# A change to a kernel

A Trainium2 kernel in raw Bass for eight cores. Each change is traced through the code before it is run; then its result is given, and at the end why.

## The inputs

From the reference program:

~~~python
kernel_name = 'mk_vit_tower_d1_tok_img256_r4_ca8fe8'
~~~

The reference program's inputs, by name, type and shape, before any split over the cores:

~~~text
x: float32 [16, 1, 224, 224]
L0_tok_W: float32 [64, 64]
L0_tok_b: float32 [64]
L0_attn_Wk: float32 [64, 64]
L0_attn_Wq: float32 [64, 64]
L0_attn_Wv: float32 [64, 64]
L0_attn_Wlr: float32 [64, 1]
L0_attn_blr: float32 [1]
L0_attn_Ws: float32 [2, 64, 64]
L0_attn_bs: float32 [2, 64]
L0_ffn_ln1_w: float32 [64]
L0_ffn_ln2_w: float32 [64]
L0_ffn_wq: float32 [64, 64]
L0_ffn_wk: float32 [32, 64]
L0_ffn_wv: float32 [32, 64]
L0_ffn_wo: float32 [64, 64]
L0_ffn_router_w: float32 [8, 64]
L0_ffn_w1: float32 [8, 170, 64]
L0_ffn_w2: float32 [8, 64, 170]
L0_ffn_w3: float32 [8, 170, 64]
~~~

## The kernel

This version passes the check below. Parts that the changes do not touch are left out, as marked.

~~~python
from contextlib import ExitStack
import numpy as np
import concourse.bass as bass
from concourse import mybir
F32 = mybir.dt.float32
F32R = mybir.dt.float32r
BF16 = mybir.dt.bfloat16
ALU = mybir.AluOpType
ACT = mybir.ActivationFunctionType
AX = mybir.AxisListType
IMAGES = 16
CORES = 8
OWN = IMAGES // CORES
SIDE = 28
TOK = SIDE * SIDE
TP = 112
NT = TOK // TP
D = 64
PATCH = 8
NH, NKV, HD = 4, 2, 16
QK = (NH + NKV) * HD
NE, HID = 8, 170
PAIRS = NE // 2
# ... lines 24 to 26 left out
PAIR_W = 2 * MAIN + TAIL_W
CHUNKS = [(0, 4), (4, 7)]
HALF = IMAGES * TOK // 2
WIDE = 512
# ... lines 31 to 34 left out
BANK = 512
def key_chunks(qt):
    keys, n = (qt + 1) * TP, -(-(qt + 1) * TP // BANK)
    return [(k * keys // n, (k + 1) * keys // n) for k in range(n)]
FILLS = sum(len(key_chunks(qt)) for qt in range(NT)) * NH
LEAST = 256
# ... lines 41 to 43 left out
Q_ROWS = 128
C_ID = 0
# ... lines 46 to 52 left out
C_PAIR = C_SELL + 3 * 128
C_DEN = C_PAIR + PAIRS * 128
# ... lines 55 to 57 left out
C_MAXROW = C_LOW32 + 1
C_RANK = C_MAXROW + NH
C_ALL = C_RANK + NT * NE
# ... lines 61 to 63 left out
def shape_constants():
# ... lines 65 to 67 left out
    for out in range(3):
        for r in range(128):
            part, d = (r % 64) // 16, r % 16
# ... lines 71 to 76 left out
            c[e, C_PAIR + p * 128 + r] = 1
            c[32 + e, C_PAIR + p * 128 + r] = 1
    for r in range(128):
        c[32 * (r // 32) + HD, C_DEN + r] = 1
    c[:, C_FOLD:C_FOLD + 64] = np.concatenate([np.eye(64), np.eye(64)])
    c[64:, C_LOW64] = -1
    c[32:64, C_LOW32] = -1
    for h in range(NH):
        c[64 + h, C_MAXROW + h] = -1
    c[:, C_RANK:C_RANK + NT * NE] = np.tile(np.arange(NE, 0, -1), NT)
    c[:, C_HALF:C_HALF + NT] = -0.5
    c[:64, C_MEAN:C_MEAN + 64] = 1 / D
    c[64:, C_MEAN + 64:C_MEAN + 128] = 1 / D
    for f in range(1, D):
        c[f, C_LESS0 + f] = 1
        c[0, C_LESS0 + f] = -1
    inv = 1.0 / 10000.0 ** (np.arange(0, HD, 2, dtype=np.float32) / HD)
    freqs = np.outer(np.arange(TOK, dtype=np.float32), inv)
# ... lines 95 to 108 left out
def vit_block(nc, A):
    ctx = ExitStack()
    with ctx:
# ... lines 112 to 115 left out
        con = sb("con", [128, C_ALL])
# ... lines 117 to 119 left out
        idb = sb("idb", [TP, TP], BF16)
        maskb = sb("maskb", [TP, TP], BF16)
        ident = con[:, C_ID:C_ID + 128]
# ... lines 123 to 142 left out
        wo = sb("wo", [128, D])
# ... lines 144 to 154 left out
        rows = [TP, NT, D]
        st = each("st", [TP, 8, NT])
        st2 = sb("st2", [TP, 8, NT])
        kx = each("kx", [Q_ROWS, NKV, TOK], F32R)
        v1 = each("v1", [TP, NT, NKV, 32])
        mx = each("mx", [TP, NT, 32])
        mx2 = each("mx2", [TP, NT - 4, NH])
# ... lines 162 to 167 left out
        wide = lambda name: first(name, [128, WIDE])
# ... lines 169 to 180 left out
        si1, t1, y1 = [[wide(f"{n}_{k}") for k in range(2)] for n in ("si1", "t1", "y1")]
# ... lines 182 to 189 left out
        qx = each("qx", [Q_ROWS, NH, TOK], F32R)
        pv = sb("pv", [128, TOK])
        yn = sb("yn", [128, TOK])
# ... lines 193 to 211 left out
        pt = sb("pt", [128, 2, NH, TOK])
# ... lines 213 to 217 left out
        P = ctx.enter_context(nc.psum_tensor("P", [128, 8, BANK], F32))
        B_GRAD, B_VAR, B_Z1, B_KMV, B_Z2, B_DA, B_DZ2, B_XS = range(8)
        B_DZ1 = B_VAR
        flat = P[:, :, :].rearrange("p b n -> p (b n)")
        def tiles(b):
            return P[0:TP, b, 0:NT * D].rearrange("p (t f) -> p t f", f=D)
        def tok_cols(c):
            t0, t1 = CHUNKS[c]
            return slice(t0 * TP, t1 * TP)
        def width(c):
            return (CHUNKS[c][1] - CHUNKS[c][0]) * TP
        def in_turn(order, **stages):
            for name in order:
                next(stages[name], None)
            for stage in stages.values():
                for _ in stage:
                    pass
# ... lines 235 to 245 stand in the diff
            **{f"patch_in{k}": f"sync: part {k} of all images' patches has landed" for k in range(PATCH_LOADS)},
            "later_loaded": "each of LATER_LOADS has landed",
            "pool_set": "Pool: one memset done (Pool's own order)",
            "first_set": "Pool: the memsets that the first stage reads are done",
            "set_done": "Pool: the remaining memsets are done",
            "dve_steps": "DVE: one step of a chain of dependent DVE instructions done",
# ... lines 252 to 301 left out
            "recall_silu1": "ACT: its silu",
            "a1_ready": "DVE: layer 1's output",
            "recall2_ps": "PE: layer 2's pre-activation",
            "recall_silu2": "ACT: its silu",
            "recalled": "DVE: layer 2's output",
            "recalled_ps": "PE: the same turned to token rows",
# ... lines 308 to 317 stand in the diff
            "pv_ps": "PE: a piece's weighted values and sums",
            "pv_saved": "ACT: a chunk of them in SBUF",
            "den_ps": "PE: each head's sum on all its rows",
            "den_log": "ACT: ln of the sum",
            "rden_ready": "ACT: 1 / sum",
            "yn_ready": "DVE: attention output of a chunk",
# ... lines 324 to 354 left out
        S = {name: sem(name) for name in signals}
# ... lines 356 to 365 left out
        in_prepare = {
# ... lines 367 to 374 left out
            "v_high": "ACT: a key head's values, product of the high parts",
            "v_saved": "DVE: the values",
            "spread0_ps": "PE: chunk 0 of two heads' rows",
            "spread1_ps": "PE: chunk 1 of two heads' rows",
            "rows0_ready": "chunk 0 of those rows in SBUF",
# ... lines 380 to 395 stand in the diff
        def spread_rows(eng, copy, i, o, c):
            dst, first, b = kx[i] if o == 2 else qx[i], 0 if o == 2 else 2 * o, spread_bank(i, o) + c
            eng.wait_ge(SP[i][f"spread{c}_ps"], o + 1)
            copy(dst[0:64, first, tok_cols(c)], P[0:64, b, 0:width(c)])
            copy(dst[0:64, first + 1, tok_cols(c)],
                 P[64:128, b, 0:width(c)]).then_inc(SP[i][f"rows{c}_ready"], 1)
# ... lines 402 to 405 left out
        for k in range(2 * PAIRS):
            part = slice(k * PAIR_W, (k + 1) * PAIR_W)
# ... lines 408 to 415 left out
        def _(sp):
# ... lines 417 to 426 left out
            for i in range(OWN):
                for c, (t0, t1) in enumerate(CHUNKS):
                    sp.wait_ge(S["out_ready"], 2 * i + c + 1)
                    sp.dma_start(A["out"][:, i * NT + t0:i * NT + t1, :], x2[i][:, t0:t1, :]).then_inc(S["out_sent"], 16)
            sp.wait_ge(S["out_sent"], 16 * 2 * OWN)
        @block.gpsimd
        def _(pool):
# ... lines 434 to 452 left out
            def slope1(g):
                w, k = GROUP_W[g], g % 2
                pool.wait_ge(S["t1_ready"], g + 1)
                nc.gpsimd.tensor_tensor(prod1[:, 0:w], t1[k][:, 0:w], si1[k][:, 0:w],
                                        ALU.mult).then_inc(S["pool_steps"], 1)
# ... lines 458 to 469 left out
            def recall():
                yield
            def memory(i):
                yield
            def prepare(i):
                if i:
                    pool.wait_ge(SM[0]["xd_ready"], 1)
                    pool.wait_ge(SM[1]["xd_ready"], 1)
                    for k in range(OWN):
                        nc.gpsimd.memset(qx[k][64:, :, :].bitcast(F32), 0.0).then_inc(S["qx_zero"], 1)
                    pool.wait_ge(S["qx_zero"], OWN)
                    for k in range(OWN):
                        scale = st[k][:, 3, :].unsqueeze(2).broadcast_to(rows)
# ... lines 483 to 506 stand in the diff
            def route(i):
                yield
            def spread(i):
                yield
            def finish(i):
                yield
            def experts(j):
                for n in range(27):
                    if n % 3 == 2 and n > 2:
                        g = n // 3 - 1
                        c, p = g // PAIRS, g % PAIRS
                        w, cols = width(c), tok_cols(c)
                        if p == 0:
                            yield
                            continue
                        if (j, c, p) == LAST_GROUP:
                            yield
                            continue
                        pool.wait_ge(S["z_ready"], 8 * j + g + 1)
                        before = zz[:, 0, 0:w] if p == 1 else zacc[:, cols]
                        ins = nc.gpsimd.tensor_tensor(zacc[:, cols], before, zz[:, g % 2, 0:w], ALU.add)
                        ins.then_inc(S["z_added"], 2 if p == 1 else 1)
                        pool.wait_ge(S["z_added"], 8 * j + g + 1)
                    yield
            second_pass(recall, memory, prepare, maxima, shift, scores, after, route, spread, experts, finish)
        @block.tensor
        def _(pe):
            mm = nc.tensor.matmul
# ... lines 535 to 549 left out
            def tiled(b, lhs, rhs, ready):
                for t in range(NT):
                    last = mm(P[0:TP, b, t * D:(t + 1) * D], lhs(t), rhs, start=True, stop=True)
                last.then_inc(ready, 1)
# ... lines 554 to 567 left out
            def variances(g):
# ... lines 569 to 573 left out
                product(4 + g % 4, con[:, C_MEAN:C_MEAN + 128], hsq[g % 2][:, 0:GROUP_W[g]], g).then_inc(S["var_ps"], 1)
# ... lines 575 to 667 left out
            mm(P[:, 0, 0:D], wq_t[:], nws[0:D, 0, 0:D], start=True, stop=True).then_inc(S["wz_ps"], 1)
            weights_split = S["weights_split"]
            def recall():
                pe.wait_ge(S["wz_pair_ready"], 1)
                for c in range(2):
                    mm(P[:, 4 + c, 0:width(c)], wz_pair[:], xt[:, tok_cols(c)], start=True, stop=True).then_inc(S["recall1_ps"], 1)
                pe.wait_ge(S["w1_pair_ready"], 1)
                for c in range(2):
                    pe.wait_ge(S["a1_ready"], c + 1)
                    mm(P[:, 6 + c, 0:width(c)], w1_pair[:], recall_t[:, tok_cols(c)], start=True,
                       stop=True).then_inc(S["recall2_ps"], 1)
                for c, (t0, t1) in enumerate(CHUNKS):
                    pe.wait_ge(S["recalled"], c + 1)
                    for t in range(t0, t1):
                        last = nc.tensor.transpose(P[0:TP, 4 + c, (t - t0) * 128:(t - t0 + 1) * 128],
                                                   recall_t[:, t * TP:(t + 1) * TP], ident)
                    last.then_inc(S["recalled_ps"], 1)
                yield
            def turned(src):
                return lambda t: src[:, t, :, :].rearrange("p a f -> p (a f)")
            def memory(i):
                yield
            def prepare(i):
# ... lines 691 to 711 left out
                for o in range(3):
                    for c in range(2):
# ... lines 714 to 717 left out
                            pe.wait_ge(S["v_saved"], 1)
                        if o == 2:
                            pe.wait_ge(S[f"rows{c}_ready"], 1)
                        bank = spread_bank(i, o) + c
                        mm(P[:, bank, 0:width(c)], sel[0:QK, o, :], qkh[i][:, tok_cols(c)], start=True, stop=False)
# ... lines 723 to 818 stand in the diff
                for t in range(NT):
                    last = mm(P[0:TP, b, t * 2 * NE:(t + 1) * 2 * NE], xm[i][:, t * TP:(t + 1) * TP], wr[:],
                              start=True, stop=True)
                last.then_inc(S["logit_ps"], 1)
                yield
            def spread(i):
                pe.wait_ge(S["wt_ready"], i + 1)
                transposes(lambda t: wt[:, t, :], 40, SPREAD_BANK[i], S["wt_ps"])
                yield
            def experts(j):
                def up(n):
                    c, p, k = n // 12, n // 3 % 4, n % 3
                    m = TAIL_W if k == 2 else MAIN
                    for b, ready, freed in ((2, "h1_ps", "silu_done"), (4, "h3_ps", "hh_ready")):
                        if n >= 2:
                            pe.wait_ge(S[freed], 24 * j + n - 1)
                        elif n == 0 and b == 2 and not j:
                            pe.wait_ge(S["exp_done"], 22 * OWN)
# ... lines 837 to 849 left out
                def down(g):
# ... lines 851 to 854 left out
                    else:
                        pe.wait_ge(S["wts_ready"], 2 * j + 2)
                        pe.wait_ge(S["den_log"], 2 * OWN)
# ... lines 858 to 862 left out
                    elif not j:
                        pe.wait_ge(S["den_log"], 2 * OWN)
# ... lines 865 to 877 left out
            def finish(j):
# ... lines 879 to 897 left out
        def _(act):
            copy = lambda out, in_: nc.scalar.activation(out, in_, ACT.Copy)
            def evacuate(dst, rows, b, ps, ready, i, per, n, S=S):
                for c in range(2):
                    act.wait_ge(S[ps], i * per + n + c)
                    copy(dst[0:rows, tok_cols(c)], P[0:rows, b + c, 0:width(c)]).then_inc(S[ready], 1)
            nc.scalar.preload_act_table_set("natural_log_exp_and_others")
            def own_saved(i):
                act.wait_ge(S["own_ps"], i + 1)
                copy(h_of[i], tiles(OWN_BANK[i])).then_inc(S["own_saved"], 1)
            def curve(dst, bank, func, bias, scale, w):
                return nc.scalar.activation(dst[:, 0:w], P[:, bank, 0:w], func, bias=bias, scale=scale)
            def rows_saved(dst, first, w, n, skip=0):
# ... lines 911 to 913 left out
                copy(dst[:, 0:m, first + skip:first + D], src[:, :, skip:]).then_inc(S["xs_saved"], 1)
# ... lines 915 to 917 left out
            def high_part(n):
# ... lines 919 to 921 left out
                nc.scalar.activation(high, raw, ACT.Copy, scale=lnw[:, ln:ln + 1]).then_inc(S["high_parts"], 1)
# ... lines 923 to 925 left out
            for g in range(GROUPS):
# ... lines 927 to 932 left out
                curve(logv[g % 2], 4 + g % 4, ACT.Ln, eps_ln[:], 1.0, w).then_inc(S["log_ready"], 1)
                act.wait_ge(S["log_ready"], g + 1)
                nc.scalar.activation(rs1[g % 2][:, 0:w], logv[g % 2][:, 0:w], ACT.Exp, scale=-0.5).then_inc(S["rs1_ready"], 1)
# ... lines 936 to 938 left out
            for g in range(GROUPS):
# ... lines 940 to 944 left out
                curve(t1[k], B_Z1, ACT.Tanh, half_bias[:, 0:1], 0.5, w).then_inc(S["t1_ready"], 1)
# ... lines 946 to 951 left out
                nc.scalar.activation(alr_rows[:, t:t + 2 * w // CHUNK], logits, ACT.Tanh, bias=half_bias[:, 2:3],
                                     scale=0.5).then_inc(S["alr_ready"], 1)
# ... lines 954 to 956 left out
                if g == 0:
                    act.wait_ge(S["xt_ps"], 1)
                    copy(xt[:, tok_cols(0)], P[:, XT_BANK, 0:width(0)]).then_inc(S["xt_saved"], 1)
                rows_saved(xs_rows[k], D, w, 2 * g + 2)
            def recall():
                for layer, (bank, given, done) in enumerate(((4, "recall1_ps", "recall_silu1"), (6, "recall2_ps", "recall_silu2"))):
                    for c in range(2):
                        act.wait_ge(S[given], c + 1)
                        nc.scalar.activation(silu_t[:, tok_cols(c)], P[:, bank + c, 0:width(c)], ACT.Silu,
                                             bias=nws[:, layer, D:D + 1]).then_inc(S[done], 1)
                yield
            def memory(i):
                S = SM[i]
                if not i:
                    nc.scalar.preload_act_table_set("natural_log_exp_and_others")
                act.wait_ge(S["xc_ready"], 1)
                nc.scalar.activation(sq[i][:], xc[i][:], ACT.Square).then_inc(S["square_pre"], 1)
                yield
                yield
                act.wait_ge(S["var_pre"], 1)
                nc.scalar.activation(st[i][:, 3:5, :], st[i][:, 1:3, :], ACT.Ln).then_inc(S["log_pre"], 1)
                act.wait_ge(S["log_pre"], 1)
                nc.scalar.activation(st[i][:, 3:5, :], st[i][:, 3:5, :], ACT.Exp, scale=-0.5).then_inc(S["rstd_pre"], 1)
                yield
            def prepare(i):
                evacuate(xh[i], 128, 4 * i, "xd_ps", "xh_ready", 0, 2, 1, SP[i])
                yield
                for c in range(2):
                    act.wait_ge(SP[i]["rope_done"], c + 1)
                    copy(qkh[i][:, tok_cols(c)], qk[i][:, tok_cols(c)]).then_inc(SP[i]["qkh_ready"], 1)
                    yield
                act.wait_ge(SP[i]["qk_ps"], 3)
                v = P[0:TP, 4 * i + 2, 0:2 * NT * NV].rearrange("p (t k g d) -> p t k g d", k=2, g=NKV, d=HD)
                for g in range(NKV):
                    copy(v1[i][:, :, g, 0:HD], v[:, :, 0, g, :]).then_inc(SP[i]["v_high"], 1)
                yield
                for o in range(3):
# ... lines 994 to 1036 stand in the diff
                evacuate(xmh, 128, AFTER_BANK[i], "xd2_ps", "xmh_ready", i, 2, 1)
                yield
                act.wait_ge(S["logit_read"], i + 1)
                nc.scalar.activation(rt[:, 1, :, :], rt[:, 0, :, :], ACT.Exp).then_inc(S["exp_r"], 1)
                yield
            def spread(i):
                evacuate(wth, 40, SPREAD_BANK[i], "wt_ps", "wth_ready", i, 2, 1)
                yield
            def finish(i):
                yield
            def experts(j):
                for n in range(26):
# ... lines 1049 to 1056 left out
                    if n % 3 == 1 and n > 1:
# ... lines 1058 to 1062 left out
                        copy(bw[:, g % 2, 0:w], P[:, 7, 0:w]).then_inc(S["bw_saved"], 1)
# ... lines 1064 to 1066 left out
        def _(dve):
# ... lines 1068 to 1114 left out
            for g in range(GROUPS):
# ... lines 1116 to 1120 left out
                V.scalar_tensor_tensor(x1f[:, cols_of(g)], P[:, g % 4, 0:GROUP_W[g]], bias_tok[:],
                                       rs1[g % 2][:, 0:GROUP_W[g]], ALU.add, ALU.mult).then_inc(S["x1f_ready"], 1)
            for i in range(OWN):
                dve.wait_ge(S["own_rstd"], i + 1)
                V.tensor_tensor(x1_of[i], own_mid[i][:], over_tiles(st[i][:, 3, :]), ALU.mult).then_inc(S["own_ready"], 1)
# ... lines 1126 to 1130 left out
            V.tensor_copy(maskb[:], con[0:TP, C_MASK:C_MASK + TP]).then_inc(S["masks_ready"], 1)
            def before_first(g):
# ... lines 1133 to 1137 left out
                V.scalar_tensor_tensor(dz1f[:, 0:w], y1[g % 2][:, 0:w], 1.0, dsum[:, 0:w], ALU.add,
                                       ALU.mult).then_inc(S["dz1_ready"], 1)
            def weighted_rows(g, bank, first, n):
# ... lines 1141 to 1147 left out
                V.scalar_tensor_tensor(dz_rows[:, 0:m, first:first + D], rates, 1.0, src, ALU.add,
                                       ALU.mult).then_inc(S["dz_saved"], 1)
            for g in range(GROUPS):
# ... lines 1151 to 1159 left out
                V.scalar_tensor_tensor(u2[:, 0:w], t2[:, 0:w], -1.0, si2[:, 0:w], ALU.add,
                                       ALU.mult).then_inc(S["step2"], 1)
# ... lines 1162 to 1169 left out
                V.tensor_tensor(dz2f[:, 0:w], u2[:, 0:w], error[:, 0:w], ALU.mult).then_inc(S["dz2_ready"], 1)
                if g == 0:
                    dve.wait_ge(S["xt_ps"], 2)
                    V.tensor_copy(xt[:, tok_cols(1)], P[:, XT_BANK + 1, 0:width(1)]).then_inc(S["xt_saved"], 1)
# ... lines 1174 to 1198 left out
            def twice(dup, src, stats, ready, at=3):
                V.tensor_tensor(dup[:], src.unsqueeze(2).broadcast_to([TP, NT, 2, D]),
                                stats[:, at, :].unsqueeze(2).unsqueeze(3).broadcast_to([TP, NT, 2, D]),
                                ALU.mult).then_inc(ready, 1)
# ... lines 1203 to 1213 left out
            def recall():
                for c in range(2):
                    cols = tok_cols(c)
                    dve.wait_ge(S["query_ps"], c + 1)
                    dve.wait_ge(S["recall_silu1"], c + 1)
                    V.tensor_tensor(recall_t[:, cols], silu_t[:, cols], P[:, QUERY_BANK[c], 0:width(c)],
                                    ALU.add).then_inc(S["a1_ready"], 1)
                for c in range(2):
                    cols = tok_cols(c)
                    dve.wait_ge(S["recall_silu2"], c + 1)
                    V.tensor_tensor(recall_t[:, cols], recall_t[:, cols], silu_t[:, cols], ALU.add).then_inc(S["recalled"], 1)
                yield
            def memory(i):
# ... lines 1227 to 1232 left out
                V.scalar_tensor_tensor(xc[i][:], over_tiles(stats[:, 0, :]), -1.0 / D, h2[i][:], ALU.mult, ALU.add).then_inc(S["xc_ready"], 1)
# ... lines 1234 to 1243 left out
            def prepare(i):
                low_parts(xs[i], xh[i], C_LOW64, 4 * i, "xh_ready", "xs_ready", 0, SP[i])
                yield
                for c in range(2):
                    cols, b = tok_cols(c), qk_bank(i, c)
                    dve.wait_ge(SP[i]["qk_ps"], c + 1)
                    V.tensor_tensor(qk[i][:, cols], P[0:QK, b, 0:width(c)], rope[:, 0, cols], ALU.mult)
                    V.tensor_tensor(qk_sin[i][:, cols], P[0:QK, b + 1, 0:width(c)], rope[:, 1, cols],
                                    ALU.mult).then_inc(SP[i]["rope_read"], 1)
                    dve.wait_ge(SP[i]["rope_read"], c + 1)
                    V.tensor_tensor(qk[i][:, cols], qk[i][:, cols], qk_sin[i][:, cols], ALU.add).then_inc(SP[i]["rope_done"], 1)
                    yield
                for c in range(2):
                    cols = tok_cols(c)
                    dve.wait_ge(SP[i]["qkh_ready"], c + 1)
                    V.tensor_tensor(qkl[i][:, cols], qk[i][:, cols], qkh[i][:, cols].bitcast(F32),
                                    ALU.subtract).then_inc(SP[i]["qkl_ready"], 1)
                dve.wait_ge(SP[i]["qk_ps"], 3)
                v = P[0:TP, 4 * i + 2, 0:2 * NT * NV].rearrange("p (t k g d) -> p t k g d", k=2, g=NKV, d=HD)
                dve.wait_ge(SP[i]["v_high"], NKV)
                for g in range(NKV):
                    last = V.tensor_tensor(v1[i][:, :, g, 0:HD], v1[i][:, :, g, 0:HD], v[:, :, 1, g, :], ALU.add)
                last.then_inc(SP[i]["v_saved"], 1)
                yield
                for o in range(3):
# ... lines 1269 to 1307 stand in the diff
                yield
                variance(x2[i][:], False, S["var_post"], link, st2, sq2[:])
                V.tensor_tensor(h2[i][:], h2[i][:], x2[i][:], ALU.add).then_inc(S["rest_ready"], 1)
                yield
                dve.wait_ge(S["rstd_post"], i + 1)
                twice(xd2, x2[i][:], st2, S["xd2_ready"])
                assert post.n == D_AFTER, post.n
                yield
            def route(i):
# ... lines 1317 to 1354 left out
            def spread(i):
                low_parts(wts[i], wth, C_LOW32, SPREAD_BANK[i], "wth_ready", "wts_ready", i)
                yield
            def experts(j):
                for n in range(27):
                    m = n - 1
                    if 0 <= m < 24:
# ... lines 1362 to 1368 left out
                        V.tensor_tensor(hh[0:r, g % 2, m % 3, 0:w], su[0:r, m % 2, 0:w],
                                        P[0:r, 4 + m % 2, 0:w], ALU.mult).then_inc(S["hh_ready"], 1)
                    if n % 3 == 2 and n > 2:
# ... lines 1372 to 1377 left out
                        V.tensor_tensor(zz[:, g % 2, 0:w], bw[:, g % 2, 0:w], P[:, 6, 0:w],
                                        ALU.mult).then_inc(S["z_ready"], 1)
                    yield
            def finish(j):
                for c, (t0, t1) in enumerate(CHUNKS):
                    dve.wait_ge(S["rest_ready"], j + 1)
                    dve.wait_ge(S["fold_ps"], 2 * j + c + 1)
                    folded = P[0:TP, 2:2 + t1 - t0, 0:D] if (j, c) == LAST_GROUP[:2] else P[0:TP, c, 0:(t1 - t0) * D].rearrange("p (t f) -> p t f", f=D)
                    V.tensor_tensor(x2[j][:, t0:t1, :], h2[j][:, t0:t1, :], folded, ALU.add).then_inc(S["out_ready"], 1)
                    yield
            second_pass(recall, memory, prepare, maxima, shift, scores, after, route, spread, experts, finish)
LOAD_FROM = [0, 1, 3, 6, 9, GROUPS]
# ... lines 1390 to 1409 stand in the diff
    n = SIDE
    patches = x.reshape(IMAGES, n, PATCH, n, PATCH).transpose(2, 4, 0, 1, 3).reshape(D, IMAGES * TOK)
    halves = np.concatenate([patches[:, :HALF], patches[:, HALF:]], 0)
    twice = lambda a: np.concatenate([a, a], 0)
    col = lambda a: a.reshape(1, -1)
# ... lines 1415 to 1436 left out
    wo = zero(128, D)
    for h in range(NH):
        wo[32 * h:32 * h + HD] = L0_ffn_wo[:, h * HD:(h + 1) * HD].T
    con, rope = shape_constants()
# ... lines 1441 to 1465 left out
~~~

## The check

Each version is built for the chip and then run in the instruction-level simulator with its race detector on. The run must end, and the outputs must be finite and agree with the reference within bounds. A version can fail by a data race, a semaphore race, a deadlock, NaN or inf, wrong values, a read of memory that it has not written, or a refusal by the build. The simulator fills memory that was never written with NaN and refuses most reads of bytes that still belong to an earlier tile.

## Change 1, to the kernel above

~~~diff
--- before.py
+++ after.py
@@ -235,11 +235,9 @@
         def fold_out(end, c, t):
             return P[0:TP, 2 + t, 0:D] if end else P[0:TP, c, t * D:(t + 1) * D]
         def second_pass(recall, memory, prepare, maxima, shift, scores, after, route, spread, experts, finish):
-            in_turn(MEMORY_TURN, o=recall(), m=memory(0), n=memory(1), p=prepare(0), q=prepare(1), x=maxima(0))
-            in_turn(SCORE_TURN, u=shift(0), s=scores(0), x=maxima(1), t=shift(1))
-            in_turn(SCORE_TURN2, s=scores(1), a=after(0), r=route(0), w=spread(0))
-            in_turn(EXPERT_TURN, e=experts(0), a=after(1), r=route(1), v=spread(1))
-            in_turn(EXPERT_TURN2, e=experts(1), f=finish(0), g=finish(1))
+            in_turn(MEMORY_TURN, o=recall(), m=memory(0), n=memory(1), p=prepare(0), q=prepare(1))
+            in_turn(SECOND_TURN, x=maxima(), u=shift(), s=scores(), a=after(0), b=after(1), r=route(0), k=route(1),
+                    w=spread(0), v=spread(1), e=experts(0), g=experts(1), f=finish(0), h=finish(1))
         signals = {
             "loaded": "each of FIRST_LOADS has landed",
             "own_in": "the patch weights and this core's own patches have landed",
@@ -308,10 +306,10 @@
             "qx_zero": "Pool: rows below the queries zeroed, then the normalised inputs x2",
             "smax_ps": "PE: one block of masked scores",
             "smax_read": "DVE: its row maximum",
-            "max_ready": "DVE: all row maxima of an image",
+            "max_ready": "DVE: the row maxima of an image's chunk 1, over both parts of the keys",
             "mxt_ps": "PE: a chunk's maxima as rows",
-            "mrow_act": "ACT: one head's maxima row, chunk 0",
-            "mrow_dve": "DVE: one head's maxima row, chunk 1",
+            "mrow_act": "ACT: a chunk's maxima row of one of heads 0 and 1",
+            "mrow_dve": "DVE: a chunk's maxima row of one of heads 2 and 3",
             "st_ps": "PE: two heads' shifted scores, keys on partitions",
             "exp_done": "ACT: their exponentials",
             "diag_done": "Pool: future keys of a diagonal block zeroed",
@@ -380,16 +378,15 @@
             "rows1_ready": "chunk 1 of those rows in SBUF",
         }
         SP = [{name: sem(f"{name}_{i}") for name in in_prepare} for i in range(OWN)]
-        RING = [[0, 1, 2, 3], [4, 5]]
+        WO_BANK = [7, 0]
         AFTER_BANK = [4, 0]
-        DEN_BANK = [4, 6]
         def qk_bank(i, c):
             return 4 * i + (0 if c else 2)
         def spread_bank(i, o):
             return 4 * i + (2 if o == 1 else 0)
         OWN_FROM = 4
         OWN_BANK = [4 + (OWN_FROM + 2 + i) % 4 for i in range(OWN)]
-        SHIFT_BANK = [6, 4]
+        CHUNK_BANK = [6, 7]
         SPREAD_BANK = [4, 0]
         XT_BANK = B_GRAD
         QUERY_BANK = [B_Z1, B_KMV]
@@ -483,24 +480,25 @@
                         nc.gpsimd.tensor_tensor(x2[k][:], xc[k][:], scale, ALU.mult).then_inc(S["qx_zero"], 1)
                     pool.wait_ge(S["qx_zero"], 2 * OWN)
                 yield
-            def maxima(i):
-                yield
-            def shift(i):
-                yield
-            def scores(i):
-                for n, (kb, q0, q1) in enumerate(PIECES):
-                    if n:
-                        yield
+            def maxima():
+                yield
+            def shift():
+                yield
+            def scores():
+                diagonals = 0
+                for n, (i, c, kb, q0, q1) in enumerate(PIECES):
                     if q0 == kb * TP:
                         for hp in range(2):
-                            pool.wait_ge(S["exp_done"], i * 22 + 2 * n + hp + 1)
-                            d = pt[0:TP, kb % 2, 2 * hp:2 * hp + 2, kb * TP:(kb + 1) * TP]
+                            pool.wait_ge(S["exp_done"], 2 * n + hp + 1)
+                            d = pt[0:TP, n % 2, 2 * hp:2 * hp + 2, kb * TP:(kb + 1) * TP]
                             nc.gpsimd.affine_select(out=d, in_=d, compare_op=ALU.is_ge, fill=0.0, base=0,
                                                     pattern=[[0, 2], [1, TP]], channel_multiplier=-1
                                                     ).then_inc(S["diag_done"], 1)
                     yield
+                    if last_of_chunk(n):
+                        yield
             def after(i):
-                for k in range(2):
+                for k in range(3):
                     yield
                 rstd(st2, S["var_post"], S["rstd_post"], i + 1)
                 yield
@@ -723,96 +721,101 @@
                         mm(P[:, bank, 0:width(c)], sel[0:QK, 3 + o, :], qkl[i][:, tok_cols(c)], start=False,
                            stop=True).then_inc(S[f"spread{c}_ps"], 1)
                     yield
-            def maxima(i):
+            def maxima():
                 pe.wait_ge(S["qx_zero"], 2 * OWN)
                 pe.wait_ge(S["masks_ready"], 1)
-                pe.wait_ge(SP[i]["rows0_ready"], 3)
-                pe.wait_ge(SP[i]["rows1_ready"], 3)
-                ring, f = RING[i], 0
-                for qt in range(NT):
-                    for h in range(NH):
-                        for k0, k1 in key_chunks(qt):
-                            if f >= len(ring):
-                                pe.wait_ge(S["smax_read"], FILLS * i + f + 1 - len(ring))
-                            wide = max(k1 - k0, LEAST)
-                            diag = max(k0, qt * TP)
-                            o = ring[f % len(ring)] * BANK - k0
-                            last = mm(flat[0:TP, o + k0:o + k0 + wide], qx[i][:, h, qt * TP:(qt + 1) * TP],
-                                      kx[i][:, h // 2, k0:k0 + wide], start=True, stop=diag >= k1)
-                            if diag < k1:
-                                last = mm(flat[0:TP, o + diag:o + k1], idb[:],
-                                          maskb[:, diag - qt * TP:k1 - qt * TP], start=False, stop=True)
-                            last.then_inc(S["smax_ps"], 1)
-                            f += 1
-                            yield
-            def shift(i):
-                pe.wait_ge(S["max_ready"], i + 1)
-                if not i:
-                    for c in range(2):
-                        pe.wait_ge(SP[1][f"rows{c}_ready"], 3)
-                for c, (t0, t1) in enumerate(CHUNKS):
-                    for t in range(t0, t1):
-                        last = mm(P[64:96, SHIFT_BANK[i] + c, (t - t0) * TP:(t - t0 + 1) * TP], mx[i][:, t, :],
-                                  ident[0:TP, 0:TP], start=True, stop=True)
-                    last.then_inc(S["mxt_ps"], 1)
-                yield
-            def scores(i):
-                if i:
-                    pe.wait_ge(S["exp_done"], 22)
+                f = 0
+                for i in range(OWN):
+                    pe.wait_ge(SP[i]["rows0_ready"], 3)
+                    pe.wait_ge(SP[i]["rows1_ready"], 3)
+                    for qt in range(NT):
+                        for h in range(NH):
+                            for k0, k1 in key_chunks(qt):
+                                if f == FIRST_FILLS:
+                                    pe.wait_ge(SP[1]["rows0_ready"], 3)
+                                    pe.wait_ge(SP[1]["rows1_ready"], 3)
+                                if fill_again(f):
+                                    pe.wait_ge(S["smax_read"], fill_again(f))
+                                wide = max(k1 - k0, LEAST)
+                                diag = max(k0, qt * TP)
+                                o = fill_bank(f) * BANK - k0
+                                last = mm(flat[0:TP, o + k0:o + k0 + wide], qx[i][:, h, qt * TP:(qt + 1) * TP],
+                                          kx[i][:, h // 2, k0:k0 + wide], start=True, stop=diag >= k1)
+                                if diag < k1:
+                                    last = mm(flat[0:TP, o + diag:o + k1], idb[:],
+                                              maskb[:, diag - qt * TP:k1 - qt * TP], start=False, stop=True)
+                                last.then_inc(S["smax_ps"], 1)
+                                f += 1
+                                yield
+            def shift():
+                for i in range(OWN):
+                    for c, (t0, t1) in enumerate(CHUNKS):
+                        if c == 0:
+                            pe.wait_ge(S["smax_read"], FILLS * i + FIRST_FILLS)
+                        else:
+                            pe.wait_ge(S["max_ready"], i + 1)
+                        if i == 0:
+                            pe.wait_ge(S["recall_silu2"], 2)
+                            for k in range(2):
+                                pe.wait_ge(SP[1][f"rows{k}_ready"], 3)
+                        else:
+                            pe.wait_ge(S["den_log"], c + 1)
+                        if i and c:
+                            pe.wait_ge(S["wo_used"], 1)
+                        for t in range(t0, t1):
+                            last = mm(P[64:96, CHUNK_BANK[c], (t - t0) * TP:(t - t0 + 1) * TP], mx[i][:, t, :],
+                                      ident[0:TP, 0:TP], start=True, stop=True)
+                        last.then_inc(S["mxt_ps"], 1)
+                        yield
+            def scores():
                 def weights(n):
-                    kb, q0, q1 = PIECES[n]
+                    i, c, kb, q0, q1 = PIECES[n]
                     for hp in range(2):
                         m = 2 * n + hp
-                        if n == 0:
-                            pe.wait_ge(S["mrow_act"], 4 * i + 2 * hp + 2)
-                            pe.wait_ge(S["mrow_dve"], 4 * i + 2 * hp + 2)
+                        if first_of_chunk(n):
+                            pe.wait_ge(S[("mrow_act", "mrow_dve")[hp]], 2 * (2 * i + c) + 2)
                         if m >= 2:
-                            pe.wait_ge(S["exp_done"], 22 * i + m - 1)
+                            pe.wait_ge(S["exp_done"], m - 1)
                         for j in range(2):
                             first_q = min(q0, q1 - LEAST)
                             last = mm(P[0:TP, (m % 2) * 2 + j, 0:q1 - first_q], kx[i][:, hp, kb * TP:(kb + 1) * TP],
                                       qx[i][:, 2 * hp + j, first_q:q1], start=True, stop=True)
                         last.then_inc(S["st_ps"], 1)
-                def values(n):
-                    kb, q0, q1 = PIECES[n]
-                    pe.wait_ge(S["exp_done"], 22 * i + 2 * n + 2)
+                def values(n, diagonals):
+                    i, c, kb, q0, q1 = PIECES[n]
+                    pe.wait_ge(S["exp_done"], 2 * n + 2)
                     if q0 == kb * TP:
-                        pe.wait_ge(S["diag_done"], 14 * i + 2 * kb + 2)
-                    c = q0 >= 448
+                        pe.wait_ge(S["diag_done"], 2 * diagonals)
                     for h in range(NH):
-                        last = mm(P[32 * h:32 * h + 32, 6 + c, q0 - 448 * c:q1 - 448 * c], v1[i][:, kb, h // 2, :],
-                                  pt[0:TP, kb % 2, h, q0:q1], start=(kb == 0), stop=(kb == (6 if c else 3)))
+                        last = mm(P[32 * h:32 * h + 32, CHUNK_BANK[c], q0 - 448 * c:q1 - 448 * c], v1[i][:, kb, h // 2, :],
+                                  pt[0:TP, n % 2, h, q0:q1], start=(kb == 0), stop=last_of_chunk(n))
                     last.then_inc(S["pv_ps"], 1)
-                weights(0)
-                yield
-                if i:
-                    pe.wait_ge(S["pv_saved"], 2)
-                else:
-                    pe.wait_ge(S["recall_silu2"], 2)
-                for n in range(1, len(PIECES) + 1):
-                    if n < len(PIECES):
-                        weights(n)
-                    yield
-                    values(n - 1)
-                    yield
+                diagonals = 0
+                for n, (i, c, kb, q0, q1) in enumerate(PIECES):
+                    weights(n)
+                    if not first_of_chunk(n):
+                        values(n - 1, diagonals)
+                    diagonals += q0 == kb * TP
+                    yield
+                    if last_of_chunk(n):
+                        values(n, diagonals)
+                        yield
             def after(i):
-                b = AFTER_BANK[i]
-                if not i:
-                    pe.wait_ge(S["mrow_act"], 4 * OWN)
-                    pe.wait_ge(S["mrow_dve"], 4 * OWN)
-                pe.wait_ge(S["pv_saved"], 2 * i + 2)
                 for c in range(2):
-                    mm(P[:, DEN_BANK[i] + c, 0:width(c)], con[:, C_DEN:C_DEN + 128], pv[:, tok_cols(c)], start=True,
+                    pe.wait_ge(S["pv_saved"], 2 * i + c + 1)
+                    mm(P[:, CHUNK_BANK[c], 0:width(c)], con[:, C_DEN:C_DEN + 128], pv[:, tok_cols(c)], start=True,
                        stop=True).then_inc(S["den_ps"], 1)
-                yield
+                    yield
                 pe.wait_ge(S["yn_ready"], 2 * i + 2)
                 if i:
                     pe.wait_ge(S["wts_ready"], 2)
-                tiled(b, lambda t: yn[:, t * TP:(t + 1) * TP], wo[:], S["wo_ps"])
+                tiled(WO_BANK[i], lambda t: yn[:, t * TP:(t + 1) * TP], wo[:], S["wo_ps"])
                 yield
             def route(i):
                 b = AFTER_BANK[i]
                 pe.wait_ge(S["xd2_ready"], i + 1)
+                if not i:
+                    pe.wait_ge(S["smax_read"], FILLS * OWN)
                 transposes(turned(xd2), 128, b, S["xd2_ps"])
                 yield
                 pe.wait_ge(S["xm_ready"], 2 * i + 2)
@@ -994,43 +997,44 @@
                     for c in ((0, 1) if i else (0,)):
                         spread_rows(act, copy, i, o, c)
                     yield
-            def maxima(i):
-                yield
-            def shift(i):
-                act.wait_ge(S["mxt_ps"], 2 * i + 1)
-                for h in range(NH):
-                    nc.scalar.activation(qx[i][64:96, h, tok_cols(0)], P[64:96, SHIFT_BANK[i], 0:width(0)], ACT.Copy,
-                                         scale=con[64:96, C_MAXROW + h:C_MAXROW + h + 1]
-                                         ).then_inc(S["mrow_act"], 1)
-                yield
-            def scores(i):
-                for n, (kb, q0, q1) in enumerate(PIECES):
+            def maxima():
+                yield
+            def shift():
+                for n in range(2 * OWN):
+                    i, c = n // 2, n % 2
+                    act.wait_ge(S["mxt_ps"], n + 1)
+                    for h in range(2):
+                        nc.scalar.activation(qx[i][64:96, h, tok_cols(c)], P[64:96, CHUNK_BANK[c], 0:width(c)], ACT.Copy,
+                                             scale=con[64:96, C_MAXROW + h:C_MAXROW + h + 1]
+                                             ).then_inc(S["mrow_act"], 1)
+                    yield
+            def scores():
+                for n, (i, c, kb, q0, q1) in enumerate(PIECES):
                     unread = max(0, q0 - (q1 - LEAST))
-                    if n:
-                        yield
-                    if kb >= 2:
-                        act.wait_ge(S["pv_ps"], 11 * i + first_piece(kb - 1))
+                    if n >= 2:
+                        act.wait_ge(S["pv_ps"], n - 1)
                     for hp in range(2):
                         m = 2 * n + hp
-                        act.wait_ge(S["st_ps"], 22 * i + m + 1)
+                        act.wait_ge(S["st_ps"], m + 1)
                         b = (m % 2) * 2
-                        nc.scalar.activation(pt[0:TP, kb % 2, 2 * hp:2 * hp + 2, q0:q1],
+                        nc.scalar.activation(pt[0:TP, n % 2, 2 * hp:2 * hp + 2, q0:q1],
                                              P[0:TP, b:b + 2, unread:unread + q1 - q0], ACT.Exp,
                                              scale=float(HD) ** -0.5).then_inc(S["exp_done"], 1)
                     yield
-                act.wait_ge(S["pv_ps"], 11 * i + 11)
-                if i:
-                    act.wait_ge(S["yn_ready"], 2 * i)
-                for c in range(2):
-                    copy(pv[:, tok_cols(c)], P[:, 6 + c, 0:width(c)]).then_inc(S["pv_saved"], 1)
+                    if last_of_chunk(n):
+                        act.wait_ge(S["pv_ps"], n + 1)
+                        if i:
+                            act.wait_ge(S["yn_ready"], c + 1)
+                        copy(pv[:, tok_cols(c)], P[:, CHUNK_BANK[c], 0:width(c)]).then_inc(S["pv_saved"], 1)
+                        yield
             def after(i):
                 for c in range(2):
                     cols = tok_cols(c)
                     act.wait_ge(S["den_ps"], 2 * i + c + 1)
-                    nc.scalar.activation(yn[:, cols], P[:, DEN_BANK[i] + c, 0:width(c)], ACT.Ln).then_inc(S["den_log"], 1)
+                    nc.scalar.activation(yn[:, cols], P[:, CHUNK_BANK[c], 0:width(c)], ACT.Ln).then_inc(S["den_log"], 1)
                     act.wait_ge(S["den_log"], 2 * i + c + 1)
                     nc.scalar.activation(yn[:, cols], yn[:, cols], ACT.Exp, scale=-1.0).then_inc(S["rden_ready"], 1)
-                yield
+                    yield
             def route(i):
                 if i:
                     act.wait_ge(S["wts_ready"], 2 * i)
@@ -1269,39 +1273,43 @@
                     if not i:
                         spread_rows(dve, V.tensor_copy, i, o, 1)
                     yield
-            def maxima(i):
+            def maxima():
                 f = 0
-                for qt in range(NT):
-                    for h in range(NH):
-                        for k0, k1 in key_chunks(qt):
-                            dve.wait_ge(S["smax_ps"], FILLS * i + f + 1)
-                            o = RING[i][f % len(RING[i])] * BANK
-                            part = mx2[i][:, qt - 4, h:h + 1] if k0 else mx[i][:, qt, h:h + 1]
-                            V.reduce_max(part, flat[0:TP, o:o + k1 - k0], axis=AX.X).then_inc(S["smax_read"], 1)
-                            f += 1
-                            yield
-                dve.wait_ge(S["smax_read"], FILLS * i + FILLS)
-                V.tensor_tensor(mx[i][:, 4:NT, 0:NH], mx[i][:, 4:NT, 0:NH], mx2[i][:],
-                                ALU.max).then_inc(S["max_ready"], 1)
-            def scores(i):
-                yield
-            def shift(i):
-                dve.wait_ge(S["mxt_ps"], 2 * i + 2)
-                for h in range(NH):
-                    V.tensor_scalar(qx[i][64:96, h, tok_cols(1)], P[64:96, SHIFT_BANK[i] + 1, 0:width(1)],
-                                    con[64:96, C_MAXROW + h:C_MAXROW + h + 1], None,
-                                    ALU.mult).then_inc(S["mrow_dve"], 1)
-                yield
+                for i in range(OWN):
+                    for qt in range(NT):
+                        for h in range(NH):
+                            for k0, k1 in key_chunks(qt):
+                                dve.wait_ge(S["smax_ps"], f + 1)
+                                o = fill_bank(f) * BANK
+                                part = mx2[i][:, qt - 4, h:h + 1] if k0 else mx[i][:, qt, h:h + 1]
+                                V.reduce_max(part, flat[0:TP, o:o + k1 - k0], axis=AX.X).then_inc(S["smax_read"], 1)
+                                f += 1
+                                if f % FILLS == 0:
+                                    dve.wait_ge(S["smax_read"], f)
+                                    V.tensor_tensor(mx[i][:, 4:NT, 0:NH], mx[i][:, 4:NT, 0:NH], mx2[i][:],
+                                                    ALU.max).then_inc(S["max_ready"], 1)
+                                yield
+            def scores():
+                yield
+            def shift():
+                for n in range(2 * OWN):
+                    i, c = n // 2, n % 2
+                    dve.wait_ge(S["mxt_ps"], n + 1)
+                    for h in range(2, NH):
+                        V.tensor_scalar(qx[i][64:96, h, tok_cols(c)], P[64:96, CHUNK_BANK[c], 0:width(c)],
+                                        con[64:96, C_MAXROW + h:C_MAXROW + h + 1], None,
+                                        ALU.mult).then_inc(S["mrow_dve"], 1)
+                    yield
             rank = con[0:TP, C_RANK:C_RANK + NT * NE].rearrange("p (t e) -> p t e", e=NE)
             def after(i):
-                b = AFTER_BANK[i]
+                b = WO_BANK[i]
                 post.round(i, D_AFTER)
                 link = post.link
                 for c in range(2):
                     dve.wait_ge(S["rden_ready"], 2 * i + c + 1)
                     V.tensor_tensor(yn[:, tok_cols(c)], pv[:, tok_cols(c)], yn[:, tok_cols(c)],
                                     ALU.mult).then_inc(S["yn_ready"], 1)
-                yield
+                    yield
                 dve.wait_ge(S["wo_ps"], i + 1)
                 V.tensor_tensor(x2[i][:], x2[i][:], tiles(b), ALU.add).then_inc(S["wo_used"], 1)
                 dve.wait_ge(S["wo_used"], i + 1)
@@ -1390,20 +1398,30 @@
 PATCH_LOADS = len(LOAD_FROM) - 1
 OWN_AT = (7, 10)
 MEMORY_TURN = "ommnmnmpnpqpqpqpqpqpqpqqq"
-SCORE_TURN = "u" + "x" * 6 + "s" + "sxx" * 18 + "ssst"
-SCORE_TURN2 = "sa" + "ssa" * 3 + "ssr" * 2 + "sr" * 8 + "sssw"
-EXPERT_TURN = "ae" + "eea" * 3 + "eeer" * 2 + "er" * 7 + "eev"
-EXPERT_TURN2 = "eeefef" + "e" * 15 + "g"
+SECOND_TURN = ("x" * 18 + "uxxxxs" + "xxxs" * 4 + "x" * 6
+               + "xxuxxs" + "xxsa" + "xxs" * 4 + "xsxs"
+               + "xxuxxas" + "xxxsxxxas" * 2 + "x" * 8
+               + "uassbr" + "sr" * 6 + "brrw"
+               + "e" + "eeb" * 3 + "eeek" * 2 + "ek" * 7 + "eev" + "e" * 5
+               + "gggfgf" + "g" * 15 + "h")
 def load_columns(k):
     first, end = LOAD_FROM[k], LOAD_FROM[k + 1]
     return GROUP_AT[first], GROUP_AT[end - 1] + GROUP_W[end - 1]
 def cols_of(g):
     return slice(GROUP_AT[g], GROUP_AT[g] + GROUP_W[g])
-PIECES = [(kb, q0, q1) for kb in range(NT)
-          for q0, q1 in (((kb * TP, 448), (448, TOK)) if kb < 4 else ((kb * TP, TOK),))]
+PIECES = [(i, c, kb, max(kb * TP, t0 * TP), t1 * TP)
+          for i in range(OWN) for c, (t0, t1) in enumerate(CHUNKS) for kb in range(t1)]
+def first_of_chunk(n):
+    return n == 0 or PIECES[n][:2] != PIECES[n - 1][:2]
+def last_of_chunk(n):
+    return n + 1 == len(PIECES) or first_of_chunk(n + 1)
+FIRST_FILLS = CHUNKS[0][1] * NH
+def fill_bank(f):
+    return f % 4 if f < FIRST_FILLS else 4 + f % 2
+def fill_again(f):
+    reach = 4 if f < FIRST_FILLS else 2
+    return max(0, f - reach + 1) if f < FIRST_FILLS or f >= FIRST_FILLS + reach else 0
 LAST_GROUP = (OWN - 1, len(CHUNKS) - 1, PAIRS - 1)
-def first_piece(kb):
-    return next(n for n, p in enumerate(PIECES) if p[0] == kb)
 def lay_out(x, L0_tok_W, L0_tok_b, L0_attn_Wk, L0_attn_Wq, L0_attn_Wv, L0_attn_Wlr, L0_attn_blr, L0_attn_Ws,
             L0_attn_bs, L0_ffn_ln1_w, L0_ffn_ln2_w, L0_ffn_wq, L0_ffn_wk, L0_ffn_wv, L0_ffn_wo, L0_ffn_router_w,
             L0_ffn_w1, L0_ffn_w2, L0_ffn_w3):
~~~

### Trace

1. The hunks in order.
 - `second_pass` collapses to two `in_turn` calls, the second over `SECOND_TURN`.
 - Signal texts change: `mrow_act` now covers heads 0 and 1, `mrow_dve` heads 2 and 3.
 - `RING`, `DEN_BANK` and `SHIFT_BANK` go; `WO_BANK = [7, 0]` and `CHUNK_BANK = [6, 7]` arrive.
 - Pool: the diagonal select on `pt` uses slot `n % 2`; `after` gets three leading yields.
 - PE: `maxima`, `shift`, `scores` run over both images; den goes to banks 6/7, wo to 7 or 0; `route(0)` waits on `smax_read`.
 - ACT: `shift` reads a chunk's maxima for heads 0 and 1; `pv` is saved per chunk.
 - DVE: `maxima` over both images, `shift` for heads 2 and 3, `after` one step longer.
 - Module: new `PIECES`, `fill_bank`, `fill_again` and turn strings.

2. Counts. `key_chunks` gives 1 for tiles 0 to 3 and 2 for tiles 4 to 6, so FILLS = 10*4 = 40 and FIRST_FILLS = 16. `PIECES` has 4+7 = 11 per image, 22 in all, so `exp_done` ends at 44, equal to the kept wait `22 * OWN`. Diagonal pieces are kb 0..3 in chunk 0 and 4..6 in chunk 1, 7 per image.

3. Are fill banks reused safely? f=0..3 take banks 0..3 with no wait; f=4 waits `smax_read` 1; f=15 waits 12. f=16,17 take banks 4,5 after both `SP[1]` rows counters reach 3, so image 1's spread is read out. f=18 waits 17, which is fill 16 read; f=79 waits 78, which is fill 77. Closed.

4. Maxima rows. Shift step 0 waits `smax_read` 16, step 1 `max_ready` 1, step 2 `smax_read` 56, step 3 `max_ready` 2. DVE issues the combining max after waiting on its own `smax_read` at f=40 and 80. The `qx` rows written belong to the chunk whose maxima are already read; the lowest query column of chunk 1's scores is min(q0, 528) >= 448. Closed.

5. Is bank 6/7 free at each shift? Image 0 waits `recall_silu2` 2 and the `SP[1]` rows. Image 1 chunk 0 waits `den_log` 1; chunk 1 waits `den_log` 2 and `wo_used` 1, since wo(0) sits in bank 7. Closed.

6. Scores. Piece 0 hp 0 waits `mrow_act` 2, hp 1 `mrow_dve` 2; piece 11 waits 6 on each; piece 15 waits 8. m=2 waits `exp_done` 1, m=43 waits 42. `values(n - 1, diagonals)` is called before the increment, so it counts pieces up to n-1; the last piece uses 14, wait 28, matching Pool's 28. Exp of piece n waits `pv_ps` n-1, meaning values(n-2) has read slot n % 2. At piece 11 that is 10, values(9), slot 1. `start=(kb == 0)` opens the full 448 or 336 columns of each head's quadrant. First values follow both mrow waits in PE order, so the maxima rows have been read. Closed.

7. Turn string. x: 18+4+12+6 = 40, then 4+2+8+2 = 56, then 4+12+8 = 80. s: 5, 8, 5, 8, as each chunk has pieces plus one step. u steps come after x 18, 42, 58 and 80, each behind the fills it needs. a: steps 0..4; step 0 follows the chunk end that gives `pv_saved` 1, and the Pool reciprocal root at step 3 meets the DVE variance at step 3. b: 1+1+3 = 5, its first after a's fifth. r: 1+6+2 = 9, the same as the old string gave image 1. e: 1+6+6+7+2+5 = 27, the length of the Pool and DVE loops. PE's `experts` loop is left out. No producer found in a later turn than its consumer.

8. `pv` and `yn`. Saving image 1 chunk 0 waits `yn_ready` 1, chunk 1 waits 2; den's read of `pv` precedes those. ACT's `Ln` into `yn` for image 1 waits `den_ps` 3, issued on PE after wo(0), whose matmuls finish in order. Closed. wo(1) in bank 0 waits `yn_ready` 4, after every exponential. `route(0)` in banks 4/5 waits `smax_read` 80. Does `post.round(1, ...)` at b's first step disturb `route(0)`? The definition of `post` and route's DVE lines are left out; after(0) has by then passed its assert. Nothing printed shows a clash.

9. The two readers of a shift bank. PE ends a chunk's rows with `last.then_inc(S["mxt_ps"], 1)`. ACT does `act.wait_ge(S["mxt_ps"], n + 1)` and reads `P[64:96, CHUNK_BANK[c], 0:width(c)]` twice. DVE does `dve.wait_ge(S["mxt_ps"], n + 1)` and reads the same `P[64:96, CHUNK_BANK[c], 0:width(c)]` twice. At n=0 both read bank 6, partitions 64 to 95, columns 0 to 447. Is either held behind the other? ACT's loop has only the `mxt_ps` wait, and so does DVE's. `mrow_act` and `mrow_dve` are awaited on PE alone. In the removed code ACT read `SHIFT_BANK[i]` and DVE read `SHIFT_BANK[i] + 1`, two different banks.

10. Does a pair of reads matter? The Trainium skill's PSUM page says any two of the three engines on one bank and 32-partition quadrant at once raise `PSUM_COLLISION`, ScalarE reading against VectorE reading included, with wrong data for colliding readers. The same shape recurs at n=1 (bank 7), n=2 (bank 6) and n=3 (bank 7). DVE may be delayed by a queued `reduce_max` at some of these, but that is timing and not order. By contrast, the value path has `dve.wait_ge(SP[i]["v_high"], NKV)` between ACT's and DVE's reads of one bank.

11. Other cross-engine pairs. Fills in banks 4/5 are read by DVE only, st banks 0..3 by ACT only after `st_ps`, den banks by ACT only, wo by DVE only. Closed.

12. Weighing. Bank reuse, counts and turn order hold in the printed lines, so neither a deadlock nor stale values is expected. The one fault found is the unordered ACT and DVE access to one bank and quadrant, met first at shift step 0, where both engines are released by the same increment. Both accesses are reads, so a detector that looks only for writes would let it through, and that is the main doubt. The forecast is a PSUM bank conflict at the first maxima shift.

Verdict before the run: it fails with a data race (chance of passing: 37 in 100).

### Result

The version failed with a data race.

~~~text
PsumBankConflict: PSUM bank conflict (core 0): Activation READ(P) and the earlier DVE READ(P) both use PSUM bank 6, partitions 64-95, and nothing orders them: the earlier instruction is DVE instruction #265 and engine Activation is only synchronized with DVE instructions through #261.
Prior Instruction I-3358 : DVE TensorScalarPtr out=[dt.float32r@qx_0_set+203056:[[3136, 32], [1, 448]]] in=[dt.float32@P_set+265216:[[4096, 32], [1, 448]], dt.float32@con_set+128188:[[1973, 32], [1, 1]]] op0=AluOpType.mult reverse0=False op1=AluOpType.bypass reverse1=False apply_transpose=False is_tensor_scalar_addr=False is_scalar_tensor_tensor=False is_tensor_tensor_scan=False negate_second_output=False  update:S[mrow_dve]++1
Current Instruction I-2428 : ACT Activation wait:S[mxt_ps]>=1 out=[dt.float32r@qx_0_set+200704:[[3136, 32], [1, 448]]] in=[dt.float32@P_set+265216:[[4096, 32], [1, 448]], 0, dt.float32@con_set+128185:[[1973, 32], [1, 1]], 0] func=ActivationFunctionType.Copy  update:S[mrow_act]++1
Prior Instruction Traceback:
  File
~~~

## Trying a fix

Step 9 found this: ACT I-2428 and DVE instruction #265 (I-3358) both read CHUNK_BANK[0], bank 6, partitions 64-95. DVE must wait for mrow_act 2 * n + 2, ACT's two reads per shift, which also covers bank 7. The traceback is cut.

~~~diff
--- before.py
+++ after.py
@@ -1296,4 +1296,5 @@
                     i, c = n // 2, n % 2
                     dve.wait_ge(S["mxt_ps"], n + 1)
+                    dve.wait_ge(S["mrow_act"], 2 * n + 2)
                     for h in range(2, NH):
                         V.tensor_scalar(qx[i][64:96, h, tok_cols(c)], P[64:96, CHUNK_BANK[c], 0:width(c)],
~~~

ACT adds 2 to mrow_act per shift, so the waits are 2, 4, 6 and 8 of a final 8, and both reads of each bank finish before DVE starts. ACT's shift needs nothing from DVE's same step, and the turn string puts its earlier needs first, so no cycle appears. The remaining risk is a second conflict or a numeric fault in left-out lines that the first message hid. Chance of passing: 83 in 100.

The patched version passed the check.

The run confirms that, in the simulator, `dve.wait_ge(S["mrow_act"], 2 * n + 2)` orders all four shifts without a deadlock and that no second fault was hidden; the patched version was not run on a chip. The patch cures the fault. It gives up the overlap of ACT's and DVE's maxima reads within a shift, which one bank and quadrant do not allow anyway. The split by heads and the turn strings stay.

## Why change 1 failed

The deciding rule, from the message and the skill's PSUM page, is that two engines may not be in one bank and 32-partition quadrant at once, even read against read. The removed code split by chunk, ACT on `SHIFT_BANK[i]` and DVE on `SHIFT_BANK[i] + 1`, so their banks differed. On a chip, overlapping reads would raise `PSUM_COLLISION` and mostly return wrong maxima. Whether these overlap in time was not run.

The trace in hindsight. The forecast was right. Steps 9 and 10 decided it, and they hold. Recounted: 40 fills and 11 pieces per image, `exp_done` 44, `diag_done` 28, 80 x steps, u after x 18, 42, 58 and 80. The result settles step 12's doubt about "a detector that looks only for writes": this one reports two reads. Steps 7 and 8 leaned in part on left-out lines (PE's `experts`, `post`, DVE's `route`). The pass of the patched version, which keeps the turn strings and bank plan, agrees with their closing in the simulator.

To carry over. When work on one PSUM tile is re-split from by bank to by head between ScalarE and VectorE, check that something orders every two accesses that the two engines make to the same bank and 32-partition quadrant, since two reads collide as well.
